# A change to a kernel

A Trainium2 kernel in raw Bass. Each change is traced through the code before it is run; then its result is given, and at the end why.

## The inputs

From the reference program:

~~~python
kernel_name = 'mk_macaron_d1_jaxref_r8_71fec9'
~~~

The reference program's inputs, by name, type and shape:

~~~text
L0_attn_x: float32 [4, 1024, 128]
L0_attn_norm1_scale: float32 [128]
L0_attn_norm2_scale: float32 [128]
L0_attn_Wq: float32 [128, 128]
L0_attn_bq: float32 [128]
L0_attn_Wk: float32 [128, 128]
L0_attn_bk: float32 [128]
L0_attn_Wv: float32 [128, 128]
L0_attn_bv: float32 [128]
L0_attn_Wg: float32 [128, 128]
L0_attn_bg: float32 [128]
L0_attn_Wo: float32 [128, 128]
L0_attn_bo: float32 [128]
L0_attn_router_W: float32 [128, 8]
L0_attn_router_b: float32 [8]
L0_attn_W1: float32 [8, 128, 512]
L0_attn_b1: float32 [8, 512]
L0_attn_W2: float32 [8, 512, 128]
L0_attn_b2: float32 [8, 128]
L0_ffn_router_w: float32 [16, 128]
L0_ffn_gate_up_w: float32 [16, 128, 256]
L0_ffn_down_w: float32 [16, 128, 128]
L0_ffn_shared_gate_w: float32 [256, 128]
L0_ffn_shared_up_w: float32 [256, 128]
L0_ffn_shared_down_w: float32 [128, 256]
~~~

## The kernel

This version passes the check below. Parts that the changes do not touch are left out, as marked.

~~~python
from contextlib import ExitStack
import numpy as np
import concourse.bass as bass
from concourse import mybir
P = 128
D = 128
BATCH = 4
SEQ_TILES = 8
TILES = BATCH * SEQ_TILES
TOKENS = TILES * P
LN_EPS = 1e-5
FFN_EXPERTS = 16
FFN_HID = 128
SHARED = 256
FFN_TILES = 2 * TOKENS // P + FFN_EXPERTS - 1
PAIRS = (FFN_TILES + 1) // 2
MOE_EXPERTS = 8
MOE_HID = 512
HID_CHUNKS = MOE_HID // P
CAPACITY = int(1.25 * (TOKENS / MOE_EXPERTS))
CAP_TILES = CAPACITY // P
MOE_TILES = MOE_EXPERTS * CAP_TILES
MOE_ROWS = MOE_TILES * P
assert CAP_TILES * P == CAPACITY
HEADS = 16
DK = D // HEADS
CHUNK = 64
# ... lines 28 to 33 stand in the diff
BF16 = mybir.dt.bfloat16
F16 = mybir.dt.float16
I32 = mybir.dt.int32
ALU = mybir.AluOpType
ACT = mybir.ActivationFunctionType
AX = mybir.AxisListType.X
# ... lines 40 to 46 stand in the diff
for _name, _width in CONST_WIDTHS.items():
    CONST_AT[_name] = (_at, _at + _width)
    _at += _width
CONST_COLS = _at
CONST_FIRST = CONST_AT["restart"][0]
ID_SHIFT = TOKENS // 2
FAR = float(2 ** 20)
def constants():
# ... lines 55 to 57 left out
    c["headmask"] = (p[:, None] // DK == np.arange(D)[None] // DK)
    c["headcol"] = (p[:, None] // DK == np.arange(HEADS)[None])
    c["ones"] = np.ones((P, FFN_EXPERTS))
    c["rev"] = np.tile(FFN_EXPERTS - np.arange(FFN_EXPERTS), (P, 1))
    c["restart"] = np.tile((np.arange(FFN_EXPERTS * TILES) % TILES) != 0, (P, 1))
# ... lines 63 to 68 stand in the diff
    cos = np.cos(angle).reshape(SEQ_TILES, P, half).transpose(1, 0, 2)
    sin = np.sin(angle).reshape(SEQ_TILES, P, half).transpose(1, 0, 2)
    c["cos"] = np.concatenate([cos, cos], -1).reshape(P, -1)
    c["sin"] = np.concatenate([sin, -sin], -1).reshape(P, -1)
    c["minus_half"] = np.full((P, 2 * BATCH), -0.5)
    c["with_eps"] = np.tile(np.repeat([0.0, LN_EPS], BATCH), (P, 1))
    return np.concatenate([c[n].astype(np.float32) for n in CONST_WIDTHS], axis=1)
def constants16():
    p = np.arange(P)
    token = P * np.arange(TILES)[None] + p[:, None]
    return np.concatenate([-1.0 * (p[:, None] >= p[None]), np.tile(np.repeat(p, SIDE), (P, 1)),
# ... lines 80 to 82 left out
class Linked:
    def __init__(self, eng, done):
        self.eng, self.done, self.n = eng, done, 0
    def __call__(self, ins):
        self.n += 1
        ins.then_inc(self.done, 1)
        self.eng.wait_ge(self.done, self.n)
class Scope:
    sems = []
    def __init__(self, nc, tag):
        self.nc, self.tag, self.stack = nc, tag, ExitStack()
    def __enter__(self):
        return self
    def __exit__(self, *a):
        self.stack.close()
    def sb(self, name, shape, dt=F32):
        return self.stack.enter_context(self.nc.sbuf_tensor(f"{self.tag}_{name}", shape, dt))
    def ps(self, name, shape=(P, 512), dt=F32):
        return self.stack.enter_context(self.nc.psum_tensor(f"{self.tag}_{name}", list(shape), dt))
    def sem(self, name):
        Scope.sems.append(self.nc.alloc_semaphore(f"{self.tag}_{name}"))
        return Scope.sems[-1]
def free_semaphores(nc):
    nc.clear_and_free_semaphores(Scope.sems)
    Scope.sems = []
# ... lines 108 to 154 left out
        last = nc.vector.bn_stats(stats[:, b, :], x[:, b, :])
    link(last)
    for b in range(BATCH):
        last = nc.vector.bn_aggr(mean_var[:, b, :], stats[:, b, :])
    last.then_inc(ready, 1)
def top_two(nc, link, values, rev, one_hots, tops, scratch):
    same, first = scratch
    shape = list(values.shape)
    by_row = lambda ap: ap.unsqueeze(len(shape) - 1).to_broadcast(shape)
    rank = rev
    while len(rank.shape) < len(shape):
        rank = rank.unsqueeze(1)
    rank = rank.to_broadcast(shape)
    for k in range(2):
        link(nc.vector.tensor_reduce(tops[k], values, axis=AX, op=ALU.max))
        link(nc.vector.tensor_tensor(same, values, by_row(tops[k]), ALU.is_equal))
        link(nc.vector.tensor_tensor(same, same, rank, ALU.mult))
        link(nc.vector.tensor_reduce(first, same, axis=AX, op=ALU.max))
# ... lines 173 to 176 left out
    def __init__(self, s, rows, back_slot, gates, depth=2):
        self.rows, self.back_slot, self.gates, self.depth = rows, back_slot, gates, depth
        self.got = [s.sb(f"back{k}", [P, 2, BATCH, D]) for k in range(depth)]
        self.arrived = [s.sem(f"back_arrived{k}") for k in range(depth)]
        self.started = 0
        self.used, self.half = s.sem("back_used"), s.sem("back_half")
# ... lines 183 to 205 left out
        self.gates, self.depth = gates, depth
        self.got = [s.sb(f"pair{k}", [P, 2, BATCH, D]) for k in range(depth)]
        self.arrived = [s.sem(f"pair_arrived{k}") for k in range(depth)]
        self.used, self.half = s.sem("pair_used"), s.sem("pair_half")
    def load(self, sp, j):
        if j >= self.depth:
            sp.wait_ge(self.used, j - self.depth + 1)
        sp.dma_start(self.got[j % self.depth][:].rearrange("p k b d -> p (k b) d"), self.steps[j]
                     ).then_inc(self.arrived[j % self.depth], 16)
# ... lines 215 to 223 left out
def shared_down_of(nc, core, hid, down_ps):
    for b in range(BATCH):
        for h in range(2):
            last = nc.tensor.matmul(down_ps[:, b * D:(b + 1) * D], hid[:, h, b * P:(b + 1) * P],
                                    core.shared_down[:, h, :], start=(h == 0), stop=(h == 1))
    return last
class SharedUnits:
    def __init__(self, s, gate, up):
        self.gate, self.up = gate, up
        self.gate_ps = [s.ps(f"gate_ps{k}") for k in range(2)]
        self.up_ps = [s.ps(f"up_ps{k}") for k in range(2)]
        self.gate_done, self.up_done, self.kept = s.sem("unit_gate_done"), s.sem("unit_up_done"), s.sem("unit_kept")
    def product(self, nc, pe, core, n, first):
        j, h = divmod(n, 2)
        if n - first >= 2:
            pe.wait_ge(self.kept, n - first - 1)
        nc.tensor.matmul(self.gate_ps[n % 2][:], core.shared_gate[:, h * P:(h + 1) * P], core.norm_t[:, j, :],
                         start=True, stop=True).then_inc(self.gate_done, 1)
        nc.tensor.matmul(self.up_ps[n % 2][:], core.shared_up[:, h * P:(h + 1) * P], core.norm_t[:, j, :],
                         start=True, stop=True).then_inc(self.up_done, 1)
    def keep(self, nc, act, n, first):
        act.wait_ge(self.gate_done, n - first + 1)
# ... lines 246 to 251 stand in the diff
    units_after = {S: (0, FRONT_UNITS)} if shared else {}
    ring = 3
    with Scope(nc, tag) as s, nc.Block(no_gpsimd_drain=True) as block:
        norm = [s.sb(f"norm{k}", [P, BATCH, D]) for k in range(ring)]
        stats = [s.sb(f"stats{k}", [P, BATCH, 6]) for k in range(2)]
        mean_var = [s.sb(f"mean_var{k}", [P, BATCH, 2]) for k in range(2)]
        var_eps, neg_mean = s.sb("var_eps", [P, BATCH]), s.sb("neg_mean", [P, BATCH])
        rstd = [s.sb(f"rstd{k}", [P, BATCH]) for k in range(2)]
        offset = [s.sb(f"offset{k}", [P, BATCH]) for k in range(2)]
        logits = s.sb("logits", [P, BATCH, S, FFN_EXPERTS])
        same = s.sb("same", [P, BATCH, S, FFN_EXPERTS])
        first = s.sb("first", [P, BATCH, S])
        t_ps = [s.ps(f"t{k}") for k in range(2)]
        logits_ps = [s.ps(f"logits_ps{k}") for k in range(2)]
        units = SharedUnits(s, *shared) if shared else None
        stats_ready, scale_ready, pool_step, vec_step = (s.sem(n) for n in ("stats_ready", "scale_ready", "pool_step", "vec_step"))
        norm_ready, turned, turn_copied, logits_done, logits_read = (
            s.sem(n) for n in ("norm_ready", "turned", "turn_copied", "logits_done", "logits_read"))
        stored = [s.sem(f"stored{k}") for k in range(ring)]
        back = PairRows(s, *combine, depth=4) if combine else None
        rows = core.norm_rows.rearrange("(b j p) d -> j p b d", p=P, j=S)
# ... lines 273 to 296 left out
                link(pool.tensor_tensor(rstd[j % 2][:], var_eps[:], core.c("minus_half")[:, 0:BATCH], ALU.pow))
# ... lines 298 to 310 left out
            def copy_turned(j):
                act.wait_ge(turned, j + 1)
                nc.scalar.activation(core.norm_t[:, j, :], t_ps[j % 2][:], ACT.Copy).then_inc(turn_copied, 1)
            def copy_logits(j):
                act.wait_ge(logits_done, j + 1)
                nc.scalar.activation(logits[:, :, j, :], logits_ps[j % 2][:, 0:BATCH * FFN_EXPERTS].rearrange("p (b e) -> p b e", b=BATCH),
                                     ACT.Copy).then_inc(logits_read, 1)
# ... lines 318 to 334 left out
            def measure(j):
                xj = core.x[:, :, j, :]
                vec.wait_ge(core.x_loaded[j], 16)
                if back:
                    back.add(nc, vec, xj, j)
                if j >= 2:
                    vec.wait_ge(scale_ready, j - 1)
                statistics(nc, link, vec, xj, stats[j % 2], mean_var[j % 2], stats_ready)
            def choose(begin, end):
                here = slice(begin, end)
                vec.wait_ge(logits_read, end)
                top_two(nc, link, logits[:, :, here, :], core.c("rev"),
                        [core.pick[k].rearrange("p (b j) e -> p b j e", b=BATCH)[:, :, here, :] for k in range(2)],
                        [core.tops[:, k, :].rearrange("p (b j) -> p b j", b=BATCH)[:, :, here] for k in range(2)],
                        (same[:, :, here, :], first[:, :, here]))
# ... lines 350 to 356 left out
            def turn(j):
                pe.wait_ge(norm_ready, j + 1)
                if j >= 2:
                    pe.wait_ge(turn_copied, j - 1)
                for b in range(BATCH):
                    last = nc.tensor.transpose(t_ps[j % 2][:, b * P:(b + 1) * P], norm[j % ring][:, b, :], core.c("ident"))
                last.then_inc(turned, 1)
# ... lines 364 to 380 left out
def rank(nc, core, tag, pick, experts, tiles, capacity=None, load=None, shared=None):
# ... lines 382 to 384 left out
    with Scope(nc, tag) as s, nc.Block(no_gpsimd_drain=True) as block:
        both = s.sb("both", [P, experts, TILES], F16)
        upto = s.sb("upto", [P, experts, TILES])
        place = s.sb("place", [P, experts, TILES])
        work = s.sb("work", [P, experts, TILES])
        used_tiles, ends, base = (s.sb(n, [P, experts]) for n in ("used_tiles", "ends", "base"))
        rounded = s.sb("rounded", [P, experts], I32)
        picked = [s.sb(f"picked{k}", [P, TILES, experts]) for k in range(2)]
        place_ready, picked_ready, pool_picked = s.sem("place_ready"), s.sem("picked_ready"), s.sem("pool_picked")
        slot = s.sb("slot", [P, 2, TILES])
        slot_int, hi_int, lo_int = (s.sb(n, [P, choices], I32) for n in ("slot_int", "hi_int", "lo_int"))
        hi16, lo16 = (s.sb(n, [P, choices], F16) for n in ("hi16", "lo16"))
        second, taken, beyond, target = (s.sb(n, [P, tiles]) for n in ("second", "taken", "beyond", "target"))
# ... lines 398 to 405 left out
        whose = s.sb("whose", [P, 1])
        tanh = s.sb("tanh", [P, 2, TILES])
        behind_ps, total_ps, token_ps, whose_ps = (s.ps(n) for n in ("behind_ps", "total_ps", "token_ps", "whose_ps"))
        second_ps = s.ps("second_ps") if capacity else None
        units = SharedUnits(s, *shared) if shared else None
        both_ready, counted, vec_step, hi_ready, hi_hot_ready, hot_ready, hot_used, tokens_done = (
            s.sem(n) for n in ("both_ready", "counted", "vec_step", "hi_ready", "hi_hot_ready", "hot_ready", "hot_used", "tokens_done"))
        whose_ready, whose_turned, tanh_done = (s.sem(n) for n in ("whose_ready", "whose_turned", "tanh_done"))
        by_expert = lambda ap: ap.rearrange("p t e -> p e t")
        flat = lambda ap: ap.rearrange("p e t -> p (e t)")
        @block.sync
        def _(sp):
            if load:
                load(sp)
        if capacity is None:
            @block.scalar
            def _(act):
                nc.scalar.activation(tanh[:], core.tops[:], ACT.Tanh, scale=0.5).then_inc(tanh_done, 1)
                for n in range(FRONT_UNITS, UNITS if shared else 0):
                    units.keep(nc, act, n, FRONT_UNITS)
        @block.gpsimd
        def _(pool):
            pool.wait_ge(place_ready, 1)
            pool.tensor_tensor(picked[1][:], pick[1], place[:].rearrange("p e t -> p t e"), ALU.mult).then_inc(pool_picked, 1)
# ... lines 430 to 445 left out
                link(nc.vector.tensor_tensor_scan(ends[:], core.c("ones")[:, 0:experts], used_tiles[:], 0.0, ALU.mult, ALU.add))
# ... lines 447 to 449 left out
                nc.vector.tensor_scalar(base[0:tiles, :], ends[0:tiles, :], core.c("part")[0:tiles, :], None,
                                        ALU.is_le, ALU.add, accum_out=whose[0:tiles, :]).then_inc(whose_ready, 1)
# ... lines 452 to 454 left out
                nc.vector.tensor_tensor(place[:], place[:], spread(core.c("expert_base"), TILES), ALU.add).then_inc(place_ready, 1)
# ... lines 456 to 493 left out
                link(nc.vector.scalar_tensor_tensor(taken[:], taken[:], 0.0, core.c("empty_row"), ALU.is_equal, ALU.mult))
# ... lines 495 to 508 left out
                nc.tensor.matmul(whose_ps[0:1, 0:tiles], whose[0:tiles, :], core.c("ident")[0:tiles, 0:tiles],
                                 start=True, stop=True).then_inc(whose_turned, 1)
# ... lines 511 to 522 left out
def ffn_experts(nc, core, tag, prepare=False, shared=None):
    ring = 4
    width = lambda pair: min(2, FFN_TILES - 2 * pair)
    with Scope(nc, tag) as s, nc.Block(no_gpsimd_drain=True) as block:
        rows = [s.sb(f"rows{k}", [P, 2, D]) for k in range(ring)]
        rows_t = [s.sb(f"rows_t{k}", [P, 2 * P]) for k in range(2)]
        gate = [s.sb(f"gate{k}", [P, 2, FFN_HID]) for k in range(2)]
        hid = [s.sb(f"hid{k}", [P, 2, FFN_HID]) for k in range(2)]
        hid_t = [s.sb(f"hid_t{k}", [P, 2 * P]) for k in range(2)]
        out = [s.sb(f"out{k}", [P, 2, D]) for k in range(2)]
        t_ps, down_ps = s.ps("t_ps"), s.ps("down_ps")
        gu_ps = [s.ps(f"gu_ps{k}", [P, 2, 2 * FFN_HID]) for k in range(2)]
        ht_ps = [s.ps(f"ht_ps{k}") for k in range(2)]
        out_ps = [s.ps(f"out_ps{k}") for k in range(2)]
        arrived = [s.sem(f"arrived{k}") for k in range(ring)]
        stored = [s.sem(f"stored{k}") for k in range(2)]
        turned, turn_copied, gu_done, silu_done, hid_ready = (
            s.sem(n) for n in ("turned", "turn_copied", "gu_done", "silu_done", "hid_ready"))
        hid_turned, hid_copied, out_done, out_copied = (
            s.sem(n) for n in ("hid_turned", "hid_copied", "out_done", "out_copied"))
# ... lines 543 to 753 left out
        def _(sp):
            load(sp)
            for j in range(S):
                sp.wait_ge(sig["r2_ready"], j + 1)
                sp.dma_start(rows[j], r2[j % 2][:]).then_inc(r2_stored[j % 2], 16)
            for k in range(2):
                sp.wait_ge(r2_stored[k], 16 * (S // 2))
# ... lines 761 to 998 left out
            def turn(what, j, src):
                ring.claim(pe, what, j)
                for b in range(BATCH):
                    last = nc.tensor.transpose(ring.bank(what, j)[:, b * P:(b + 1) * P], src(b), core.c("ident"))
                ring.fill(last, what, j)
# ... lines 1004 to 1088 left out
def moe_experts(nc, core, tag):
# ... lines 1090 to 1093 left out
    with Scope(nc, tag) as s, nc.Block(no_gpsimd_drain=True) as block:
# ... lines 1095 to 1137 left out
            def turn(e):
                for k, (lo, hi) in enumerate(parts):
                    pe.wait_ge(arrived[e % 2][k], 16 * (hi - lo) * (e // 2 + 1))
                    if e >= 1:
                        pe.wait_ge(turn_copied, 2 * (e - 1) + k + 1)
                    for t in range(lo, hi):
                        last = nc.tensor.transpose(t_ps[k][:, (t - lo) * P:(t - lo + 1) * P], rows[e % 2][:, t, :], core.c("ident"))
                    last.then_inc(turned, 1)
# ... lines 1146 to 1181 left out
        def _(vec):
            def copy_turned(e):
                for k, (lo, hi) in enumerate(parts):
                    vec.wait_ge(turned, 2 * e + k + 1)
                    if e >= 2 and k == 0:
                        vec.wait_ge(hid_done, len(units) * (e - 1))
                    nc.vector.tensor_scalar(rows_t[e % 2][:, lo * P:hi * P], t_ps[k][:, 0:(hi - lo) * P], core.norm2[:], None, ALU.mult
                                            ).then_inc(turn_copied, 1)
            copy_turned(0)
            for e in range(MOE_EXPERTS):
                nc.vector.tensor_tensor(core.x[:, :, e, :], core.x[:, :, e, :], core.a1[:, :, e, :], ALU.add)
                if e + 1 < MOE_EXPERTS:
                    copy_turned(e + 1)
                for k, (lo, hi) in enumerate(parts):
                    vec.wait_ge(out_done, 2 * e + k + 1)
                    if k == 0 and e >= 2:
# ... lines 1198 to 1270 stand in the diff
        return stack.enter_context(nc.sbuf_tensor(f"core_{name}", shape, dt))
    core.x = sb("x", [P, BATCH, SEQ_TILES, D])
    core.a1 = sb("a1", [P, BATCH, SEQ_TILES, D])
    core.norm_t = core.a1[:].rearrange("p b j d -> p (b j d)").rearrange("p (j n) -> p j n", j=SEQ_TILES)
    core.const = sb("const", [P, CONST_COLS])
# ... lines 1276 to 1300 left out
    core.logits = sb("logits", [P, TILES, MOE_EXPERTS])
    core.gates = sb("gates", [P, 2, TILES])
    core.moe_gates = sb("moe_gates", [P, 2, TILES])
    core.back_slot = sb("back_slot", [P, 2, TILES], I32)
# ... lines 1305 to 1316 stand in the diff
    sem = lambda name: stack.enter_context(nc.semaphore(f"core_{name}"))
    core.x_loaded = [sem(f"x_loaded{j}") for j in range(SEQ_TILES)]
    core.const_loaded, core.shared_loaded, core.rank_loaded = sem("const_loaded"), sem("shared_loaded"), sem("rank_loaded")
    core.experts_loaded, core.bias_loaded = sem("experts_loaded"), sem("bias_loaded")
    core.attention_loaded, core.moe_loaded = sem("attention_loaded"), sem("moe_loaded")
    core.out_stored = sem("out_stored")
def build(nc, w, x, out):
    Scope.sems = []
    with ExitStack() as stack:
        core = allocate(nc, stack)
        add_semaphores(nc, core, stack)
        ffn_back = (core.ffn_out_rows, core.back_slot, core.gates)
        moe_back = (core.moe_pairs, core.moe_gates)
        with Scope(nc, "phase1") as first:
            shared = (first.sb("shared_gates", [P, UNITS, BATCH * P]), core.shared_ups)
            ffn_front(nc, core, "front1", load=lambda sp: load_first(sp, core, w, x), shared=shared)
            rank(nc, core, "rank1", core.pick, FFN_EXPERTS, 2 * PAIRS, load=lambda sp: load_rest(sp, core, w), shared=shared)
            ffn_experts(nc, core, "ffn1", prepare=True, shared=shared)
        free_semaphores(nc)
# ... lines 1336 to 1345 stand in the diff
    w1="W1", b1="b1", w2="W2", b2="b2",
)
FFN_PLAIN = dict(gate_up="gate_up_w", down="down_w")
FFN_TURNED = dict(ffn_router="router_w", shared_gate="shared_gate_w", shared_up="shared_up_w", shared_down="shared_down_w")
# ... lines 1350 to 1372 left out
~~~

## The check

Each version is built for the chip and then run in the instruction-level simulator with its race detector on. The run must end, and the outputs must be finite and agree with the reference within bounds. A version can fail by a data race, a semaphore race, a deadlock, NaN or inf, wrong values, a read of memory that it has not written, or a refusal by the build. The simulator fills memory that was never written with NaN and refuses most reads of bytes that still belong to an earlier tile.

## Change 1, to the kernel above

~~~diff
--- before.py
+++ after.py
@@ -28,6 +28,9 @@
 HOT, SIDE = 16, 2
 FRONT_UNITS, UNITS = 4, 2 * SEQ_TILES
 ATTENTION_AHEAD = (3, 5, 5, 7, 8, 8, 8, 8)
+GROUPS = 2 * BATCH + 1
+ROW = D + 1
+BLOCKS = TILES + 1
 BIAS_COLS = 5 * D + MOE_EXPERTS * D
 DEN_EPS = 1e-6
 F32 = mybir.dt.float32
@@ -40,7 +43,8 @@
 CONST_WIDTHS = dict(
     ident=P, rev=FFN_EXPERTS, minus_half=2 * BATCH, with_eps=2 * BATCH,
     restart=FFN_EXPERTS * TILES, part=1, ones=FFN_EXPERTS,
-    expert_base=MOE_EXPERTS, empty_row=MOE_TILES, headmask=D, headcol=HEADS, cos=SEQ_TILES * DK, sin=SEQ_TILES * DK,
+    expert_base=MOE_EXPERTS, empty_row=MOE_TILES,
+    lead=FFN_EXPERTS, expert_row=FFN_EXPERTS, restart9=FFN_EXPERTS * GROUPS, codes=2 * TILES, spare_row=2 * PAIRS, headmask=D, headcol=HEADS, cos=SEQ_TILES * DK, sin=SEQ_TILES * DK,
 )
 CONST_AT = {}
 _at = 0
@@ -63,6 +67,11 @@
     c["part"] = p[:, None]
     c["empty_row"] = 2 * TOKENS + P * np.arange(MOE_TILES)[None] + p[:, None] - ID_SHIFT
     c["expert_base"] = np.tile(CAPACITY * np.arange(MOE_EXPERTS), (P, 1))
+    c["lead"] = np.tile(BLOCKS * np.arange(FFN_EXPERTS), (P, 1))
+    c["expert_row"] = np.tile(P * BLOCKS * np.arange(FFN_EXPERTS), (P, 1))
+    c["restart9"] = np.tile((np.arange(FFN_EXPERTS * GROUPS) % GROUPS) != 0, (P, 1))
+    c["codes"] = P * np.arange(2 * TILES)[None] + p[:, None]
+    c["spare_row"] = 2 * TOKENS + P * np.arange(2 * PAIRS)[None] + p[:, None]
     half = DK // 2
     inv = (1.0 / 10000.0 ** (np.arange(half, dtype=np.float32) / half)).astype(np.float32)
     angle = (np.arange(SEQ_TILES * P, dtype=np.float32)[:, None] * inv[None]).astype(np.float32)
@@ -246,6 +255,9 @@
         nc.scalar.activation(self.gate[:, n, :], self.gate_ps[n % 2][:], ACT.Silu)
         act.wait_ge(self.up_done, n - first + 1)
         nc.scalar.activation(self.up[:, n, :], self.up_ps[n % 2][:], ACT.Copy).then_inc(self.kept, 1)
+def units_at(i):
+    first = 2 * max(i - 2, 0)
+    return first, (2 * (i - 1) if i >= 2 else first)
 def ffn_front(nc, core, tag, combine=None, load=None, shared=None):
     S = SEQ_TILES
     choices_after = {5: ((0, 4),), 7: ((4, 7), (7, 8))} if combine else {7: ((0, 3), (3, 6), (6, 8))}
@@ -1198,73 +1210,393 @@
                         vec.wait_ge(stored[e % 2], 16 * CAP_TILES * (e // 2))
                     nc.vector.tensor_copy(out[e % 2][:, lo:hi, :], out_ps[k][:, 0:(hi - lo) * D].rearrange("p (t d) -> p t d", d=D)
                                           ).then_inc(out_copied, 1)
-def ffn_last(nc, core, tag, combine, out):
+def front_scatter(nc, core, tag, combine, shared):
+    S = SEQ_TILES
+    ring = 3
+    tiles = 2 * PAIRS
+    with Scope(nc, tag) as s, nc.Block(no_gpsimd_drain=True) as block:
+        norm = [s.sb(f"norm{k}", [P, 2, BATCH, ROW]) for k in range(ring)]
+        stats = [s.sb(f"stats{k}", [P, BATCH, 6]) for k in range(2)]
+        mean_var = [s.sb(f"mean_var{k}", [P, BATCH, 2]) for k in range(2)]
+        var_eps = [s.sb(f"var_eps{k}", [P, BATCH]) for k in range(2)]
+        neg_mean = [s.sb(f"neg_mean{k}", [P, BATCH]) for k in range(2)]
+        rstd = [s.sb(f"rstd{k}", [P, BATCH]) for k in range(2)]
+        offset = [s.sb(f"offset{k}", [P, BATCH]) for k in range(2)]
+        logits = s.sb("logits", [P, BATCH, S, FFN_EXPERTS])
+        same = s.sb("same", [P, BATCH, FFN_EXPERTS])
+        first = s.sb("first", [P, BATCH])
+        picks = [s.sb(f"picks{k}", [P, FFN_EXPERTS, GROUPS], F16) for k in range(2)]
+        upto = [s.sb(f"upto{k}", [P, FFN_EXPERTS, GROUPS], F16) for k in range(2)]
+        chosen = s.sb("chosen", [P, 2 * BATCH, FFN_EXPERTS])
+        slot = s.sb("slot", [P, 2 * BATCH])
+        slot_int = s.sb("slot_int", [P, S, 2 * BATCH], I32)
+        tanh = s.sb("tanh", [P, 2, TILES])
+        count, used, ends, begin, ahead, left, inside, at = (
+            s.sb(n, [P, FFN_EXPERTS]) for n in ("count", "used", "ends", "begin", "ahead", "left", "inside", "at"))
+        rounded = s.sb("rounded", [P, FFN_EXPERTS], I32)
+        whose, block_of, filled = (s.sb(n, [P, 1]) for n in ("whose", "block_of", "filled"))
+        filled_wide = s.sb("filled_wide", [P, P])
+        t_ps = [s.ps(f"t{k}") for k in range(2)]
+        logits_ps, place_ps = s.ps("logits_ps"), s.ps("place_ps")
+        units = SharedUnits(s, *shared)
+        stats_ready, root_ready, scale_ready, vec_step = (s.sem(n) for n in ("stats_ready", "root_ready", "scale_ready", "vec_step"))
+        norm_ready, copied, turned, turn_copied, logits_done, logits_read = (
+            s.sem(n) for n in ("norm_ready", "copied", "turned", "turn_copied", "logits_done", "logits_read"))
+        picked, placed, place_read, slots_ready, tops_ready, tanh_done = (
+            s.sem(n) for n in ("picked", "placed", "place_read", "slots_ready", "tops_ready", "tanh_done"))
+        totals_done, table_ready, table_turned = (s.sem(n) for n in ("totals_done", "table_ready", "table_turned"))
+        row_end = s.sb("row_end", [1, FFN_EXPERTS], I32)
+        blank = s.sb("blank", [P, ROW])
+        ends_ready, blanked = s.sem("ends_ready"), s.sem("blanked")
+        scattered = [s.sem(f"scattered{k}") for k in range(ring)]
+        back = PairRows(s, *combine, depth=4)
+        @block.sync
+        def _(sp):
+            for j in range(back.depth):
+                back.load(sp, j)
+            for j in range(back.depth, S):
+                back.load(sp, j)
+            sp.wait_ge(ends_ready, 1)
+            for e in range(FFN_EXPERTS):
+                n = sp.value_load(row_end[0:1, e:e + 1], min_val=0, max_val=(FFN_EXPERTS * BLOCKS - 1) * P)
+                sp.dma_start(core.expert_rows[bass.ds(n, P), :], blank[:]).then_inc(blanked, 16)
+            sp.wait_ge(blanked, 16 * FFN_EXPERTS)
+        @block.gpsimd
+        def _(pool):
+            for i in range(S + 1):
+                if i < S:
+                    pool.wait_ge(stats_ready, i + 1)
+                    if i >= 2:
+                        pool.wait_ge(norm_ready, i - 1)
+                    pool.tensor_tensor(rstd[i % 2][:], var_eps[i % 2][:], core.c("minus_half")[:, 0:BATCH], ALU.pow).then_inc(root_ready, 1)
+                    pool.wait_ge(root_ready, i + 1)
+                    pool.tensor_tensor(offset[i % 2][:], neg_mean[i % 2][:], rstd[i % 2][:], ALU.mult).then_inc(scale_ready, 1)
+                j = i - 1
+                if j >= 0:
+                    pool.wait_ge(copied, j + 1)
+                    pool.wait_ge(slots_ready, j + 1)
+                    for k in range(2):
+                        for b in range(BATCH):
+                            g = k * BATCH + b
+                            pool.indirect_dma_start(
+                                out=core.expert_rows, out_offset=bass.IndirectOffsetOnAxis(ap=slot_int[:, j, g:g + 1], axis=0),
+                                in_=norm[j % ring][:, k, b, :], in_offset=None,
+                            ).then_inc(scattered[j % ring], 16)
+            for k in range(ring):
+                pool.wait_ge(scattered[k], 16 * 2 * BATCH * len(range(k, S, ring)))
+        @block.scalar
+        def _(act):
+            def normalise(j):
+                act.wait_ge(scale_ready, j + 1)
+                if j >= ring:
+                    act.wait_ge(turned, j - ring + 1)
+                    act.wait_ge(scattered[j % ring], 16 * 2 * BATCH * (j // ring))
+                for b in range(BATCH):
+                    last = nc.scalar.activation(norm[j % ring][:, 0, b, 0:D], core.x[:, b, j, :], ACT.Identity,
+                                                bias=offset[j % 2][:, b:b + 1], scale=rstd[j % 2][:, b:b + 1])
+                last.then_inc(norm_ready, 1)
+            def copy_turned(j):
+                act.wait_ge(turned, j + 1)
+                nc.scalar.activation(core.norm_t[:, j, :], t_ps[j % 2][:], ACT.Copy).then_inc(turn_copied, 1)
+            def second_copy(j):
+                act.wait_ge(norm_ready, j + 1)
+                nc.scalar.activation(norm[j % ring][:, 1, :, 0:D], norm[j % ring][:, 0, :, 0:D], ACT.Copy).then_inc(copied, 1)
+            def copy_logits(j):
+                act.wait_ge(logits_done, j + 1)
+                nc.scalar.activation(logits[:, :, j, :], logits_ps[:, 0:BATCH * FFN_EXPERTS].rearrange("p (b e) -> p b e", b=BATCH),
+                                     ACT.Copy).then_inc(logits_read, 1)
+            for i in range(S + 2):
+                if i < S:
+                    normalise(i)
+                    copy_turned(i)
+                if 0 <= i - 1 < S:
+                    copy_logits(i - 1)
+                if i < S:
+                    second_copy(i)
+                for n in range(*units_at(i)):
+                    units.keep(nc, act, n, 0)
+            act.wait_ge(tops_ready, 1)
+            nc.scalar.activation(tanh[:], core.tops[:], ACT.Tanh, scale=0.5).then_inc(tanh_done, 1)
+        @block.vector
+        def _(vec):
+            link = Linked(vec, vec_step)
+            link(nc.vector.memset(blank[:], 0.0))
+            def measure(j):
+                xj = core.x[:, :, j, :]
+                back.add(nc, vec, xj, j)
+                for b in range(BATCH):
+                    last = nc.vector.bn_stats(stats[j % 2][:, b, :], xj[:, b, :])
+                link(last)
+                for b in range(BATCH):
+                    last = nc.vector.bn_aggr(mean_var[j % 2][:, b, :], stats[j % 2][:, b, :])
+                link(last)
+                if j >= 2:
+                    vec.wait_ge(scale_ready, j - 1)
+                nc.vector.tensor_scalar(neg_mean[j % 2][:], mean_var[j % 2][:, :, 0], -1.0, None, ALU.mult)
+                nc.vector.tensor_scalar(var_eps[j % 2][:], mean_var[j % 2][:, :, 1], LN_EPS, None, ALU.add).then_inc(stats_ready, 1)
+            def choose(j):
+                mine = picks[j % 2]
+                lead = core.c("lead") if j == 0 else upto[(j - 1) % 2][:, :, GROUPS - 1]
+                nc.vector.tensor_copy(mine[:, :, 0], lead)
+                vec.wait_ge(logits_read, j + 1)
+                top_two(nc, link, logits[:, :, j, :], core.c("rev"),
+                        [mine[:, :, 1 + k * BATCH:1 + (k + 1) * BATCH].rearrange("p e b -> p b e") for k in range(2)],
+                        [core.tops[:, k, :].rearrange("p (b j) -> p b j", b=BATCH)[:, :, j] for k in range(2)],
+                        (same[:], first[:]))
+                flat = lambda ap: ap.rearrange("p e g -> p (e g)")
+                nc.vector.tensor_tensor_scan(flat(upto[j % 2][:]), core.c("restart9"), flat(mine[:]), 0.0, ALU.mult, ALU.add
+                                             ).then_inc(picked, 1)
+            def slots(j):
+                if j >= ring:
+                    vec.wait_ge(scattered[j % ring], 16 * 2 * BATCH * (j // ring))
+                codes = core.c("codes").rearrange("p (k b j) -> p k b j", k=2, b=BATCH)[:, :, :, j]
+                nc.vector.tensor_copy(norm[j % ring][:, :, :, D].bitcast(I32), codes)
+                vec.wait_ge(placed, j + 1)
+                by_group = lambda ap: ap.rearrange("p e g -> p g e")
+                place = place_ps[:, 0:FFN_EXPERTS * 2 * BATCH].rearrange("p (e g) -> p e g", e=FFN_EXPERTS)
+                nc.vector.tensor_tensor(chosen[:], by_group(place), by_group(picks[j % 2][:, :, 1:]), ALU.mult).then_inc(place_read, 1)
+                vec.wait_ge(place_read, j + 1)
+                link(nc.vector.tensor_reduce(slot[:], chosen[:], axis=AX, op=ALU.add))
+                nc.vector.tensor_copy(slot_int[:, j, :], slot[:]).then_inc(slots_ready, 1)
+                vec.wait_ge(slots_ready, j + 1)
+            def table():
+                rows = slice(0, tiles)
+                vec.wait_ge(totals_done, 1)
+                nc.vector.tensor_copy(row_end[:], place_ps[0:1, 0:FFN_EXPERTS]).then_inc(ends_ready, 1)
+                link(nc.vector.tensor_tensor(count[rows, :], place_ps[rows, 0:FFN_EXPERTS], core.c("expert_row")[rows, :], ALU.subtract))
+                link(nc.vector.tensor_scalar(rounded[rows, :], count[rows, :], float(P - 1), None, ALU.add))
+                link(nc.vector.tensor_single_scalar(rounded[rows, :], rounded[rows, :], 7, ALU.arith_shift_right))
+                link(nc.vector.tensor_copy(used[rows, :], rounded[rows, :]))
+                link(nc.vector.tensor_tensor_scan(ends[rows, :], core.c("ones")[rows, :], used[rows, :], 0.0, ALU.mult, ALU.add))
+                link(nc.vector.tensor_tensor(begin[rows, :], ends[rows, :], used[rows, :], ALU.subtract))
+                link(nc.vector.tensor_scalar(ahead[rows, :], begin[rows, :], core.c("part")[rows, :], -float(P), ALU.subtract, ALU.mult))
+                link(nc.vector.tensor_tensor(left[rows, :], count[rows, :], ahead[rows, :], ALU.subtract))
+                link(nc.vector.scalar_tensor_tensor(inside[rows, :], ahead[rows, :], 0.0, left[rows, :], ALU.is_ge, ALU.mult))
+                nc.vector.tensor_reduce(filled[rows, :], inside[rows, :], axis=AX, op=ALU.max)
+                link(nc.vector.tensor_tensor(at[rows, :], ahead[rows, :], core.c("expert_row")[rows, :], ALU.add))
+                link(nc.vector.scalar_tensor_tensor(at[rows, :], inside[rows, :], 0.0, at[rows, :], ALU.is_gt, ALU.mult))
+                link(nc.vector.tensor_reduce(block_of[rows, :], at[rows, :], axis=AX, op=ALU.add))
+                nc.vector.tensor_copy(filled_wide[rows, :], filled[rows, :].to_broadcast([tiles, P]))
+                nc.vector.tensor_scalar(begin[rows, :], ends[rows, :], core.c("part")[rows, :], None,
+                                        ALU.is_le, ALU.add, accum_out=whose[rows, :]).then_inc(table_ready, 1)
+                vec.wait_ge(table_turned, 1)
+                nc.vector.tensor_scalar(core.tile_block[:], t_ps[0][0:1, tiles:2 * tiles], 1.0 / P, None, ALU.mult)
+                nc.vector.tensor_scalar(core.expert_ids[:], t_ps[0][0:1, 0:tiles], float(FFN_EXPERTS - 1), None, ALU.min)
+                link(nc.vector.tensor_scalar(core.valid[:], t_ps[1][:, 0:tiles], core.c("part"), None, ALU.is_gt))
+                nc.vector.scalar_tensor_tensor(core.spare[:], core.valid[:], 0.0, core.c("spare_row"), ALU.is_equal, ALU.mult)
+                vec.wait_ge(tanh_done, 1)
+                nc.vector.tensor_scalar(core.gates[:], tanh[:], 0.25, 0.25, ALU.mult, ALU.add)
+            for i in range(S + 1):
+                if i < S:
+                    measure(i)
+                if i >= 1:
+                    choose(i - 1)
+                    slots(i - 1)
+            nc.vector.sem_inc(tops_ready, 1)
+            table()
+        @block.tensor
+        def _(pe):
+            def turn(j):
+                pe.wait_ge(norm_ready, j + 1)
+                if j >= 2:
+                    pe.wait_ge(turn_copied, j - 1)
+                for b in range(BATCH):
+                    last = nc.tensor.transpose(t_ps[j % 2][:, b * P:(b + 1) * P], norm[j % ring][:, 0, b, 0:D], core.c("ident"))
+                last.then_inc(turned, 1)
+            def route(j):
+                pe.wait_ge(turn_copied, j + 1)
+                if j >= 1:
+                    pe.wait_ge(logits_read, j)
+                for b in range(BATCH):
+                    last = nc.tensor.matmul(
+                        logits_ps[:, b * FFN_EXPERTS:(b + 1) * FFN_EXPERTS], core.norm_t[:, j, b * P:(b + 1) * P],
+                        core.ffn_router[:], start=True, stop=True)
+                last.then_inc(logits_done, 1)
+            def place(j):
+                pe.wait_ge(picked, j + 1)
+                if j >= 1:
+                    pe.wait_ge(place_read, j)
+                out = place_ps[:, 0:FFN_EXPERTS * 2 * BATCH].rearrange("p (e g) -> p e g", e=FFN_EXPERTS)
+                nc.tensor.matmul(out, core.ones16[:], upto[j % 2][:, :, 1:], start=True, stop=False)
+                nc.tensor.matmul(out, core.const16[:, 0:P], picks[j % 2][:, :, 1:], start=False, stop=True).then_inc(placed, 1)
+            for i in range(S + 2):
+                if i < S:
+                    turn(i)
+                    route(i)
+                lo, hi = units_at(i)
+                if hi > lo:
+                    units.product(nc, pe, core, lo, 0)
+                if 0 <= i - 1 < S:
+                    place(i - 1)
+                for n in range(lo + 1, hi):
+                    units.product(nc, pe, core, n, 0)
+                if i == S:
+                    pe.wait_ge(place_read, S)
+                    nc.tensor.matmul(place_ps[0:tiles, 0:FFN_EXPERTS], core.ones16[:, 0:tiles], upto[(S - 1) % 2][:, :, GROUPS - 1],
+                                     start=True, stop=True).then_inc(totals_done, 1)
+            pe.wait_ge(table_ready, 1)
+            pe.wait_ge(turn_copied, S)
+            ident = core.c("ident")[0:tiles, 0:tiles]
+            nc.tensor.matmul(t_ps[0][0:1, 0:tiles], whose[0:tiles, :], ident, start=True, stop=True)
+            nc.tensor.matmul(t_ps[0][0:1, tiles:2 * tiles], block_of[0:tiles, :], ident, start=True, stop=True)
+            nc.tensor.matmul(t_ps[1][:, 0:tiles], filled_wide[0:tiles, :], ident, start=True, stop=True).then_inc(table_turned, 1)
+def ffn_scatter(nc, core, tag, shared):
+    ring, deep = 5, 4
+    width = lambda pair: min(2, FFN_TILES - 2 * pair)
+    with Scope(nc, tag) as s, nc.Block(no_gpsimd_drain=True) as block:
+        rows = [s.sb(f"rows{k}", [P, 2, ROW]) for k in range(ring)]
+        rows_t = [s.sb(f"rows_t{k}", [P, 2 * P]) for k in range(2)]
+        gate = [s.sb(f"gate{k}", [P, 2, FFN_HID]) for k in range(2)]
+        hid = [s.sb(f"hid{k}", [P, 2, FFN_HID]) for k in range(2)]
+        hid_t = [s.sb(f"hid_t{k}", [P, 2 * P]) for k in range(2)]
+        out = [s.sb(f"out{k}", [P, 2, D]) for k in range(deep)]
+        code = s.sb("code", [P, 2 * PAIRS])
+        target = s.sb("target", [P, 2 * PAIRS], I32)
+        t_ps, down_ps = s.ps("t_ps"), s.ps("down_ps")
+        gu_ps = [s.ps(f"gu_ps{k}", [P, 2, 2 * FFN_HID]) for k in range(2)]
+        ht_ps = [s.ps(f"ht_ps{k}") for k in range(2)]
+        out_ps = [s.ps(f"out_ps{k}") for k in range(2)]
+        arrived = [s.sem(f"arrived{k}") for k in range(ring)]
+        stored = [s.sem(f"stored{k}") for k in range(deep)]
+        turned, turn_copied, gu_done, silu_done, hid_ready = (
+            s.sem(n) for n in ("turned", "turn_copied", "gu_done", "silu_done", "hid_ready"))
+        hid_turned, hid_copied, out_done, out_copied, code_read, target_ready = (
+            s.sem(n) for n in ("hid_turned", "hid_copied", "out_done", "out_copied", "code_read", "target_ready"))
+        shared_ready, shared_done, x_updated = s.sem("shared_ready"), s.sem("shared_done"), s.sem("x_updated")
+        landed = lambda i: 32 * (i // ring) + 16 * width(i)
+        @block.sync
+        def _(sp):
+            for i in range(PAIRS):
+                if i >= ring:
+                    sp.wait_ge(turned, i - ring + 1)
+                    sp.wait_ge(code_read, i - ring + 1)
+                for h in range(width(i)):
+                    n = sp.value_load(core.tile_block[0:1, 2 * i + h:2 * i + h + 1], min_val=0, max_val=FFN_EXPERTS * BLOCKS - 1)
+                    sp.dma_start(rows[i % ring][:, h, :], core.expert_rows[bass.ds(n * P, P), :]).then_inc(arrived[i % ring], 16)
+        @block.gpsimd
+        def _(pool):
+            for q in range(PAIRS):
+                pool.wait_ge(target_ready, q + 1)
+                pool.wait_ge(out_copied, q + 1)
+                for h in range(width(q)):
+                    n = 2 * q + h
+                    pool.indirect_dma_start(
+                        out=core.ffn_pairs, out_offset=bass.IndirectOffsetOnAxis(ap=target[:, n:n + 1], axis=0),
+                        in_=out[q % deep][:, h, :], in_offset=None,
+                    ).then_inc(stored[q % deep], 16)
+            for k in range(deep):
+                pool.wait_ge(stored[k], 16 * sum(width(q) for q in range(k, PAIRS, deep)))
+        @block.tensor
+        def _(pe):
+            expert = {}
+            for i in range(PAIRS + 3):
+                if i < PAIRS:
+                    pe.wait_ge(arrived[i % ring], landed(i))
+                    if i >= 1:
+                        pe.wait_ge(turn_copied, i)
+                    for h in range(width(i)):
+                        last = nc.tensor.transpose(t_ps[:, h * P:(h + 1) * P], rows[i % ring][:, h, 0:D], core.c("ident"))
+                    last.then_inc(turned, 1)
+                q = i - 1
+                if 0 <= q < PAIRS:
+                    for h in range(width(q)):
+                        expert[2 * q + h] = pe.value_load(
+                            core.expert_ids[0:1, 2 * q + h:2 * q + h + 1], min_val=0, max_val=FFN_EXPERTS - 1)
+                    pe.wait_ge(turn_copied, q + 1)
+                    for h in range(width(q)):
+                        last = nc.tensor.matmul(gu_ps[q % 2][:, h, :], rows_t[q % 2][:, h * P:(h + 1) * P],
+                                                core.gate_up[:, expert[2 * q + h], :], start=True, stop=True)
+                    last.then_inc(gu_done, 1)
+                q = i - 2
+                if 0 <= q < PAIRS:
+                    pe.wait_ge(hid_ready, q + 1)
+                    for h in range(width(q)):
+                        last = nc.tensor.transpose(ht_ps[q % 2][:, h * P:(h + 1) * P], hid[q % 2][:, h, :], core.c("ident"))
+                    last.then_inc(hid_turned, 1)
+                q = i - 3
+                if 0 <= q < PAIRS:
+                    pe.wait_ge(hid_copied, q + 1)
+                    if q >= 2:
+                        pe.wait_ge(out_copied, q - 1)
+                    for h in range(width(q)):
+                        last = nc.tensor.matmul(out_ps[q % 2][:, h * P:(h + 1) * P], hid_t[q % 2][:, h * P:(h + 1) * P],
+                                                core.down[:, expert.pop(2 * q + h), :], start=True, stop=True)
+                    last.then_inc(out_done, 1)
+                if i % 4 == 3 and i // 4 < SEQ_TILES:
+                    j = i // 4
+                    pe.wait_ge(shared_ready, j + 1)
+                    if j >= 1:
+                        pe.wait_ge(x_updated, j)
+                    shared_down_of(nc, core, shared[0][:, 2 * j:2 * j + 2, :], down_ps).then_inc(shared_done, 1)
+        @block.scalar
+        def _(act):
+            for i in range(PAIRS + 3):
+                if i < PAIRS:
+                    act.wait_ge(turned, i + 1)
+                    if i >= 2:
+                        act.wait_ge(gu_done, i - 1)
+                    nc.scalar.activation(rows_t[i % 2][:, 0:width(i) * P], t_ps[:, 0:width(i) * P], ACT.Copy).then_inc(turn_copied, 1)
+                q = i - 1
+                if 0 <= q < PAIRS:
+                    act.wait_ge(gu_done, q + 1)
+                    if q >= 2:
+                        act.wait_ge(hid_ready, q - 1)
+                    nc.scalar.activation(gate[q % 2][:, 0:width(q), :], gu_ps[q % 2][:, 0:width(q), 0:FFN_HID], ACT.Silu).then_inc(silu_done, 1)
+                q = i - 3
+                if 0 <= q < PAIRS:
+                    act.wait_ge(out_done, q + 1)
+                    if q >= deep:
+                        act.wait_ge(stored[q % deep], 32 * (q // deep))
+                    nc.scalar.activation(out[q % deep][:, 0:width(q), :], out_ps[q % 2][:, 0:width(q) * P].rearrange("p (h d) -> p h d", d=D),
+                                         ACT.Copy).then_inc(out_copied, 1)
+        @block.vector
+        def _(vec):
+            for i in range(PAIRS + 2):
+                q = i - 1
+                if 0 <= q < PAIRS:
+                    vec.wait_ge(silu_done, q + 1)
+                    if q >= 2:
+                        vec.wait_ge(hid_turned, q - 1)
+                    nc.vector.tensor_tensor(hid[q % 2][:, 0:width(q), :], gate[q % 2][:, 0:width(q), :],
+                                            gu_ps[q % 2][:, 0:width(q), FFN_HID:], ALU.mult).then_inc(hid_ready, 1)
+                    vec.wait_ge(arrived[q % ring], landed(q))
+                    here = slice(2 * q, 2 * q + width(q))
+                    nc.vector.tensor_tensor(code[:, here], rows[q % ring][:, 0:width(q), D].bitcast(I32), core.valid[:, here], ALU.mult
+                                            ).then_inc(code_read, 1)
+                    vec.wait_ge(code_read, q + 1)
+                    nc.vector.tensor_tensor(target[:, here], code[:, here], core.spare[:, here], ALU.add).then_inc(target_ready, 1)
+                q = i - 2
+                if 0 <= q < PAIRS:
+                    vec.wait_ge(hid_turned, q + 1)
+                    if q >= 2:
+                        vec.wait_ge(out_done, q - 1)
+                    nc.vector.tensor_copy(hid_t[q % 2][:, 0:width(q) * P], ht_ps[q % 2][:, 0:width(q) * P]).then_inc(hid_copied, 1)
+                if i % 4 == 1 and i // 4 < SEQ_TILES:
+                    both = [part[:, i // 4 * 2:i // 4 * 2 + 2, :] for part in shared]
+                    nc.vector.tensor_tensor(both[0], both[0], both[1], ALU.mult).then_inc(shared_ready, 1)
+                if i % 4 == 0 and 1 <= i // 4 <= SEQ_TILES:
+                    j = i // 4 - 1
+                    vec.wait_ge(shared_done, j + 1)
+                    xj = core.x[:, :, j, :]
+                    nc.vector.scalar_tensor_tensor(xj, down_ps[:].rearrange("p (b d) -> p b d", d=D), 0.5, xj, ALU.mult, ALU.add
+                                                   ).then_inc(x_updated, 1)
+def last_sum(nc, core, tag, combine, out):
     out_steps = out.rearrange("b (j p) d -> j p b d", p=P)
     with Scope(nc, tag) as s, nc.Block(no_gpsimd_drain=True) as block:
-        back = Returned(s, *combine)
-        gate = s.sb("gate", [P, 2, BATCH * P])
-        hid = [s.sb(f"hid{k}", [P, 2, BATCH * P]) for k in range(2)]
-        gate_ps = [s.ps(f"gate_ps{k}") for k in range(2)]
-        up_ps = [s.ps(f"up_ps{k}") for k in range(2)]
-        down_ps = [s.ps(f"down_ps{k}") for k in range(2)]
-        gate_done, up_done, silu_done, hid_ready, down_done, shared_added = (
-            s.sem(n) for n in ("gate_done", "up_done", "silu_done", "hid_ready", "down_done", "shared_added"))
+        back = PairRows(s, *combine, depth=SEQ_TILES)
         out_stored = core.out_stored
-        @block.gpsimd
-        def _(pool):
-            back.gather_until(pool, 2 * BATCH * SEQ_TILES)
-        @block.scalar
-        def _(act):
-            for j in range(SEQ_TILES):
-                for h in range(2):
-                    act.wait_ge(gate_done, 2 * j + h + 1)
-                    if j >= 1:
-                        act.wait_ge(hid_ready, 2 * (j - 1) + h + 1)
-                    nc.scalar.activation(gate[:, h, :], gate_ps[h][:], ACT.Silu).then_inc(silu_done, 1)
-        @block.vector
-        def _(vec):
-            def hidden(j):
-                for h in range(2):
-                    vec.wait_ge(silu_done, 2 * j + h + 1)
-                    vec.wait_ge(up_done, 2 * j + h + 1)
-                    if h == 0 and j >= 2:
-                        vec.wait_ge(down_done, j - 1)
-                    nc.vector.tensor_tensor(hid[j % 2][:, h, :], gate[:, h, :], up_ps[h][:], ALU.mult).then_inc(hid_ready, 1)
-            hidden(0)
-            for j in range(SEQ_TILES):
-                if j + 1 < SEQ_TILES:
-                    hidden(j + 1)
-                xj = core.x[:, :, j, :]
-                vec.wait_ge(down_done, j + 1)
-                nc.vector.scalar_tensor_tensor(
-                    xj, down_ps[j % 2][:].rearrange("p (b d) -> p b d", d=D), 0.5, xj, ALU.mult, ALU.add
-                ).then_inc(shared_added, 1)
-                vec.wait_ge(shared_added, j + 1)
-                back.add(nc, vec, xj, j)
-        @block.tensor
-        def _(pe):
-            for i in range(SEQ_TILES + 1):
-                for h in range(2 if i < SEQ_TILES else 0):
-                    if i >= 1:
-                        pe.wait_ge(silu_done, 2 * (i - 1) + h + 1)
-                    nc.tensor.matmul(gate_ps[h][:], core.shared_gate[:, h * P:(h + 1) * P], core.norm_t[:, i, :],
-                                     start=True, stop=True).then_inc(gate_done, 1)
-                    if i >= 1:
-                        pe.wait_ge(hid_ready, 2 * (i - 1) + h + 1)
-                    nc.tensor.matmul(up_ps[h][:], core.shared_up[:, h * P:(h + 1) * P], core.norm_t[:, i, :],
-                                     start=True, stop=True).then_inc(up_done, 1)
-                q = i - 1
-                if q >= 0:
-                    pe.wait_ge(hid_ready, 2 * q + 2)
-                    if q >= 2:
-                        pe.wait_ge(shared_added, q - 1)
-                    shared_down_of(nc, core, hid[q % 2], down_ps[q % 2]).then_inc(down_done, 1)
         @block.sync
         def _(sp):
+            for j in range(SEQ_TILES):
+                back.load(sp, j)
             for j in range(SEQ_TILES):
                 sp.wait_ge(back.used, j + 1)
                 sp.dma_start(out_steps[j], core.x[:, :, j, :]).then_inc(out_stored, 16)
             sp.wait_ge(out_stored, 16 * SEQ_TILES)
+        @block.vector
+        def _(vec):
+            for j in range(SEQ_TILES):
+                back.add(nc, vec, core.x[:, :, j, :], j)
 def allocate(nc, stack):
     core = Core()
     def sb(name, shape, dt=F32):
@@ -1305,12 +1637,16 @@
     core.gather_id = sb("gather_id", [P, 2 * PAIRS], I32)
     core.scatter_id = sb("scatter_id", [P, MOE_TILES], I32)
     core.expert_ids = sb("expert_ids", [1, 2 * PAIRS], I32)
+    core.tile_block = sb("tile_block", [1, 2 * PAIRS], I32)
+    core.valid, core.spare = sb("valid", [P, 2 * PAIRS]), sb("spare", [P, 2 * PAIRS])
     core.pick = [core.pick_all[:, k, :].rearrange("p (t e) -> p t e", e=FFN_EXPERTS) for k in range(2)]
     core.moe_pick = [core.pick_all[:, k, 0:TILES * MOE_EXPERTS].rearrange("p (t e) -> p t e", e=MOE_EXPERTS) for k in range(2)]
     core.c = lambda name: core.const[:, CONST_AT[name][0]:CONST_AT[name][1]]
     core.norm_rows = nc.dram_tensor("norm_rows", [TOKENS, D], F32, kind="Internal").ap()
     core.ffn_out_rows = nc.dram_tensor("ffn_out_rows", [FFN_TILES * P, D], F32, kind="Internal").ap()
     core.moe_rows = nc.dram_tensor("moe_rows", [TOKENS, D], F32, kind="Internal").ap()
+    core.expert_rows = nc.dram_tensor("expert_rows", [FFN_EXPERTS * BLOCKS * P, ROW], F32, kind="Internal").ap()
+    core.ffn_pairs = nc.dram_tensor("ffn_pairs", [2 * TOKENS + 2 * PAIRS * P, D], F32, kind="Internal").ap()
     core.moe_pairs = nc.dram_tensor("moe_pairs", [2 * TOKENS + MOE_ROWS, D], F32, kind="Internal").ap()
     return core
 def add_semaphores(nc, core, stack):
@@ -1336,10 +1672,11 @@
         attention(nc, core, "attn", ffn_back, load=lambda sp: load_moe(sp, core, w))
         rank(nc, core, "rank2", core.moe_pick, MOE_EXPERTS, MOE_TILES, CAPACITY)
         moe_experts(nc, core, "moe")
-        ffn_front(nc, core, "front3", moe_back)
-        rank(nc, core, "rank3", core.pick, FFN_EXPERTS, 2 * PAIRS)
-        ffn_experts(nc, core, "ffn3")
-        ffn_last(nc, core, "last", ffn_back, out)
+        with Scope(nc, "phase3") as third:
+            shared = (third.sb("shared_gates", [P, UNITS, BATCH * P]), core.shared_ups)
+            front_scatter(nc, core, "front3", moe_back, shared)
+            ffn_scatter(nc, core, "ffn3", shared)
+        last_sum(nc, core, "last", (core.ffn_pairs, core.gates), out)
 PLAIN = dict(
     wq="Wq", wk="Wk", wv="Wv", wg="Wg", wo="Wo", bq="bq", bk="bk", bv="bv", bg="bg", bo="bo",
     norm1="norm1_scale", norm2="norm2_scale", moe_router="router_W", router_bias="router_b",
~~~

### Trace

1. Hunks in order.
- Constants: `GROUPS` = 9, `ROW` = 129, `BLOCKS` = 33; also FFN_TILES = 79, PAIRS = 40, `tiles` = 80.
- `CONST_WIDTHS` and `constants()`: `lead`, `expert_row`, `restart9`, `codes`, `spare_row`, 320 columns, all after `restart`.
- `units_at(i)`: which shared units run at step i.
- `ffn_last` goes; `front_scatter`, `ffn_scatter`, `last_sum` come, with their own buffers and semaphores.
- `allocate`: `tile_block`, `valid`, `spare`, DRAM `expert_rows` [67584, 129], `ffn_pairs` [18432, 128].
- `build`: phase 3 with `shared_gates`.

2. Space. PSUM in `front_scatter`: `t_ps` 2, `logits_ps`, `place_ps`, units 4, which is 8 banks. In `ffn_scatter`: 2+2+2+2 = 8. SBUF per partition in front: `shared_gates` 32 KiB, `PairRows` 16 KiB, `norm` 12,384 bytes, `logits` 2 KiB. The core's weight tiles are left out, so no total can be formed. Semaphores allocated since `free_semaphores` depend on lines left out.

3. `units_at`: i = 0, 1, 2 give empty ranges; i = 3 gives (2, 4)? `first` = 2·max(i−2, 0): i = 2 gives first 0, end 2; i = 3 gives (2, 4); i = 9 gives (14, 16). So i = 2 is (0, 2), not empty, and all 16 units run. Unit n reads `norm_t[:, n//2]` with n//2 = i−2, behind `route`'s wait `turn_copied`. Bank reuse waits on `kept` ≥ n−1.

4. Deadlock? PE at step i: turn(i), route(i), unit lo, place(i−1), unit lo+1. ACT: normalise(i), copy_turned(i), copy_logits(i−1), second_copy(i), keeps. DVE: measure(i), choose(i−1), slots(i−1). route(i) waits `logits_read` ≥ i, given by copy_logits(i−1) right after copy_turned(i). place(i−1) needs choose(i−1), which needs the same copy. Keep of lo+1 follows place(i−1), and choose(i−1) needs nothing later in ACT. normalise(3) waits `scattered[0]` ≥ 128, issued by Pool at step 1 after `copied` and `slots_ready` 1. Pool's step i+1 needs measure(i+1), after slots(i−1), which needs scatter i−4. No cycle forms. Final `scattered` counts: 384, 384, 256 for tiles {0,3,6}, {1,4,7}, {2,5}.

5. Front ordering. `rstd[i%2]` is rewritten after `norm_ready` ≥ i−1; `var_eps` after `scale_ready` ≥ j−1. `mean_var[j%2]` is rewritten two trips later, with linked waits between. `norm` column D is written before `slots_ready`, the rest before `copied`; Pool waits on both. `place_ps` reuse waits `place_read`. `picks[j%2]` is rewritten in choose(j+2), after DVE waited `placed` ≥ j+1.

6. Same-engine read in `choose`: `tensor_copy(mine[:, :, 0], lead)` reads `upto[(j-1)%2]`, written by the scan that incremented `picked`. DVE waited `placed` ≥ j in slots(j−1), and PE waited `picked` ≥ j before that, which orders it. The scan reads the one-hots from `top_two`; whether its final write is linked lies in left-out lines 173 to 176, though every printed step there is linked.

7. `tops_ready`: `nc.vector.sem_inc(tops_ready, 1)` stands alone. The Trainium skill (PSUM — Partial Sum Buffer) says an increment on a sequencer-only instruction can fire before earlier engine work completes. Here it follows `vec.wait_ge(slots_ready, 8)`, and `core.tops` of tile 7 came from linked `tensor_reduce` calls earlier, so the writes are complete when ACT reads them.

8. Slot values. The scan restarts at g = 0 with the carry. The matmul gives ones·upto − (p ≥ col)·picks, so a picked token gets 128·lead + earlier count + rank among lower partitions, using `-1.0 * (p[:, None] >= p[None])`. `lead` up to 495 plus at most 32 per partition and expert is exact in F16. `ones16` is made in left-out lines. An expert holds at most 4096 rows, and its region is 4224.

9. `table`. Totals = 128·33·e + count; subtracting `expert_row` gives count. For tile t, `ahead` = 128(t − begin), `inside` is positive only for the owner. Example: count 300, begin 0: tiles 0, 1, 2 fill 300, 172, 44; `valid` = filled > p. `filled` is unlinked but three links pass before `filled_wide`. `block_of`/128 is a whole number below 528. `row_end` copy and the next instruction both read `place_ps` on one engine. The late matmuls into `t_ps` wait `turn_copied` ≥ 8 and each is a single group, so clearing bits leaves the data. `begin` is overwritten after its linked read.

10. Blank stores against scatters. Sync: `sp.wait_ge(ends_ready, 1)`, then `expert_rows[ds(n, P)] <- blank`, rows count to count+127 of each expert. Scatters write rows below count: disjoint bytes, also between experts since 4096+128 = 4224. Nothing orders these stores after scatter 7: `ends_ready` follows slots(7), and Pool's scatter 7 starts on the same `slots_ready`. Scatters of consecutive tiles, and the 8 within one tile, are likewise unordered and name the whole `core.expert_rows` as `out`. The addressed rows differ. Whether the detector judges by addressed rows or by the whole operand, the Trainium skill does not say; this stays open. The `max_val` 527·128 = 67456 plus 128 fits 67584.

11. Unwritten reads in `ffn_scatter`. A partial tile reads scattered rows and then blank rows. An unused tile has `block_of` 0 and reads rows 0 to 127 of expert 0, covered by its scatters plus its blank. Both Pool and Sync wait for their DMAs before the block ends. Invalid rows: code 0 times valid 0, plus `spare` 8192+128n+p, at most 18303 for n = 78. Codes are stored as I32 bits in an F32 column and only moved by DMA; the transposes take `0:D`.

12. `ffn_scatter` counts. `landed(39)` = 32·7+16 = 240; slot 4 gets pairs 4…34 (224) plus one DMA. `stored[3]`: 9·32+16 = 304. Reload of `rows` waits `turned` and `code_read`. `gu_ps[q%2]` reuse: PE step q waited `hid_ready` ≥ q−1 before the matmul at step q+1. `ht_ps` reuse at step q+2: step q+1 waited `hid_copied` ≥ q−1. ACT and DVE on `gu_ps` are ordered by `silu_done`. `out` reuse waits 32·(q//4). Shared work at i = 1…29, 3…31, 4…32 covers j = 0…7; DVE's wait at i = 4j+4 needs PE step 4j+3, which needs only earlier DVE steps. Two DMAs share `arrived[k]`, but only their full sum is awaited.

13. `last_sum`. Codes run k·4096 + b·1024 + j·128 + p, every one below 8192 written once. The `steps` view of `PairRows` is left out; its load merges `(k b)`, consistent with that order. Depth 8 needs no reuse wait; stores wait `back.used`. `x` updates finish in the previous block. Weights for phase 3 and `load_moe` are unchanged by the diff; `core.shared_ups` is allocated out of view.

14. Weighing. No certain fault appears in the printed lines: counts, banks and indices agree. The riskiest new access is the blank store into `expert_rows` beside scatter 7, closed only by `row_end` starting at each expert's count. Next come builder acceptance of the F16 scan output, the bitcast column and the unseen SBUF total. The forecast is a pass, with a race report or a build refusal as the main alternatives.

Verdict before the run: it passes the check (chance of passing: 57 in 100).

### Result

The version passed the check. It also gave the right result on a Trainium2 chip.

## Why change 1 passed

A near version produced NaN or inf:

~~~text
NonfiniteError: expert_rows has 1161 nan elements, 7.03125%
~~~

From that version to this one (the hunks that bear on the fault; one other is left out):

~~~diff
--- before.py
+++ after.py
@@ -31,4 +31,5 @@
 GROUPS = 2 * BATCH + 1
 ROW = D + 1
+BLOCKS = TILES + 1
 BIAS_COLS = 5 * D + MOE_EXPERTS * D
 DEN_EPS = 1e-6
@@ -67,6 +68,6 @@
     c["empty_row"] = 2 * TOKENS + P * np.arange(MOE_TILES)[None] + p[:, None] - ID_SHIFT
     c["expert_base"] = np.tile(CAPACITY * np.arange(MOE_EXPERTS), (P, 1))
-    c["lead"] = np.tile(TOKENS // P * np.arange(FFN_EXPERTS), (P, 1))
-    c["expert_row"] = np.tile(TOKENS * np.arange(FFN_EXPERTS), (P, 1))
+    c["lead"] = np.tile(BLOCKS * np.arange(FFN_EXPERTS), (P, 1))
+    c["expert_row"] = np.tile(P * BLOCKS * np.arange(FFN_EXPERTS), (P, 1))
     c["restart9"] = np.tile((np.arange(FFN_EXPERTS * GROUPS) % GROUPS) != 0, (P, 1))
     c["codes"] = P * np.arange(2 * TILES)[None] + p[:, None]
@@ -1245,4 +1246,7 @@
             s.sem(n) for n in ("picked", "placed", "place_read", "slots_ready", "tops_ready", "tanh_done"))
         totals_done, table_ready, table_turned = (s.sem(n) for n in ("totals_done", "table_ready", "table_turned"))
+        row_end = s.sb("row_end", [1, FFN_EXPERTS], I32)
+        blank = s.sb("blank", [P, ROW])
+        ends_ready, blanked = s.sem("ends_ready"), s.sem("blanked")
         scattered = [s.sem(f"scattered{k}") for k in range(ring)]
         back = PairRows(s, *combine, depth=4)
@@ -1253,4 +1257,9 @@
             for j in range(back.depth, S):
                 back.load(sp, j)
+            sp.wait_ge(ends_ready, 1)
+            for e in range(FFN_EXPERTS):
+                n = sp.value_load(row_end[0:1, e:e + 1], min_val=0, max_val=(FFN_EXPERTS * BLOCKS - 1) * P)
+                sp.dma_start(core.expert_rows[bass.ds(n, P), :], blank[:]).then_inc(blanked, 16)
+            sp.wait_ge(blanked, 16 * FFN_EXPERTS)
         @block.gpsimd
         def _(pool):
@@ -1312,4 +1321,5 @@
         def _(vec):
             link = Linked(vec, vec_step)
+            link(nc.vector.memset(blank[:], 0.0))
             def measure(j):
                 xj = core.x[:, :, j, :]
@@ -1353,4 +1363,5 @@
                 rows = slice(0, tiles)
                 vec.wait_ge(totals_done, 1)
+                nc.vector.tensor_copy(row_end[:], place_ps[0:1, 0:FFN_EXPERTS]).then_inc(ends_ready, 1)
                 link(nc.vector.tensor_tensor(count[rows, :], place_ps[rows, 0:FFN_EXPERTS], core.c("expert_row")[rows, :], ALU.subtract))
                 link(nc.vector.tensor_scalar(rounded[rows, :], count[rows, :], float(P - 1), None, ALU.add))
@@ -1635,5 +1646,5 @@
     core.ffn_out_rows = nc.dram_tensor("ffn_out_rows", [FFN_TILES * P, D], F32, kind="Internal").ap()
     core.moe_rows = nc.dram_tensor("moe_rows", [TOKENS, D], F32, kind="Internal").ap()
-    core.expert_rows = nc.dram_tensor("expert_rows", [FFN_EXPERTS * TOKENS, ROW], F32, kind="Internal").ap()
+    core.expert_rows = nc.dram_tensor("expert_rows", [FFN_EXPERTS * BLOCKS * P, ROW], F32, kind="Internal").ap()
     core.ffn_pairs = nc.dram_tensor("ffn_pairs", [2 * TOKENS + 2 * PAIRS * P, D], F32, kind="Internal").ap()
     core.moe_pairs = nc.dram_tensor("moe_pairs", [2 * TOKENS + MOE_ROWS, D], F32, kind="Internal").ap()
~~~

The weak place is the load in `ffn_scatter`, `rows[i % ring][:, h, :] <- core.expert_rows[bass.ds(n * P, P), :]`. It always reads 128 rows, while the scatters write only `count` rows per expert. The check fills unwritten memory with NaN, so the tail of an expert's last tile must be written too.

The near version lacked that write. Its message fits one tile load: 1161 = 9 × 129, and 1161 / (128 × 129) = 7.03125%, so nine rows were unwritten, likely the tail of a partial tile. `core.valid` masks only the codes, after the load.

This version closes it with `sp.dma_start(core.expert_rows[bass.ds(n, P), :], blank[:])`, once per expert. `n` comes from `row_end`, the expert's base plus its count, and `blank` is zeroed by a linked memset. `sp.wait_ge(blanked, 16 * FFN_EXPERTS)` holds the block until the stores land. `BLOCKS = TILES + 1` gives each expert 4224 rows, so 128 zero rows after at most 4096 never reach the next expert's rows.

The rule comes from the check's NaN fill and the message. The near version on a chip: not run.

The trace in hindsight. Steps 10 and 11 decided it: blank rows start at each count, 4096 + 128 = 4224.

Step 3 opened with "i = 0, 1, 2 give empty ranges"; i = 2 gives (0, 2), as the step itself corrected. Step 11's "Invalid rows: code 0 times valid 0" fails for an unused tile, which reads expert 0's scattered rows with real codes; `valid` 0 alone cancels them.

The pass settles step 10's doubt: the detector accepted blank stores beside scatter 7. It also settles the F16 scan, bitcast column and SBUF total. Steps 2, 6, 8 and 13 rested partly on left-out lines.

To carry over. Where a change scatters a data-dependent number of rows into DRAM and reloads them in whole 128-row tiles, check who writes the rows past each count, and that this padding fits inside each region at the largest count.
